# A change to a kernel

A Trainium2 kernel in raw Bass for eight cores. Each change is traced through the code before it is run; then its result is given, and at the end why.

## The inputs

From the reference program:

~~~python
kernel_name = 'mk_seq_postln_d1_jaxref_1024_518ee9'
def setup_inputs(seed: int = 0):
    np.random.seed(seed)
    _w = jnp.asarray
    def _L0_attn_setup():
        import jax, jax.numpy as jnp
        import numpy as np
        GAMMA = 0.9
        SCALE_BASE = 512.0
        def _xpos(x, downscale=False):
            B, L, D = x.shape
            half = D // 2
            scale_vec = (jnp.arange(0, D, 2, dtype=jnp.float32) + 0.4 * D) / (1.4 * D)
            power = jnp.arange(L, dtype=jnp.float32) / SCALE_BASE
            scale = scale_vec[None, :] ** power[:, None]
            if downscale:
                scale = 1.0 / scale
            inv_freq = 1.0 / 10000.0 ** (jnp.arange(half, dtype=jnp.float32) / half)
            sinusoid = jnp.arange(L, dtype=jnp.float32)[:, None] * inv_freq[None, :]
            sin = jnp.repeat(jnp.sin(sinusoid) * scale, 2, axis=-1)
            cos = jnp.repeat(jnp.cos(sinusoid) * scale, 2, axis=-1)
            x_even = x[..., 0::2]
            x_odd = x[..., 1::2]
            rot = jnp.stack((-x_odd, x_even), axis=-1).reshape(x.shape)
            return x * cos + rot * sin
        def _get_D(seq_len):
            n = jnp.arange(seq_len, dtype=jnp.float32)[:, None]
            m = jnp.arange(seq_len, dtype=jnp.float32)[None, :]
            D = GAMMA ** jnp.abs(n - m)
            return D
        key = jax.random.key(seed)
        k1, k2, k3, k4 = jax.random.split(key, 4)
        B, L, H, Dh = (8, 2048, 1024, 1024)
        X = jax.random.normal(k1, (B, L, H), dtype=jnp.float32)
        W_Q = jax.random.normal(k2, (H, Dh), dtype=jnp.float32) / H
        W_K = jax.random.normal(k3, (H, Dh), dtype=jnp.float32) / H
        W_V = jax.random.normal(k4, (H, Dh), dtype=jnp.float32) / H
        return {'X': X, 'W_Q': W_Q, 'W_K': W_K, 'W_V': W_V}
    _L0_attn_in = _L0_attn_setup()
    def _L0_ffn_setup():
        import jax, jax.numpy as jnp
        import numpy as np
        D_MODEL = 1024
        D_FF = 4096
        NUM_EXPERTS = 8
        TOP_K = 2
        BATCH = 4
        SEQ = 2048
        key = jax.random.key(seed)
        ks = jax.random.split(key, 8)
        s = 0.02
        x = jax.random.normal(ks[0], (BATCH, SEQ, D_MODEL), dtype=jnp.float32)
        router_w = jax.random.normal(ks[1], (D_MODEL, NUM_EXPERTS), dtype=jnp.float32) * s
        router_b = jnp.zeros((NUM_EXPERTS,), dtype=jnp.float32)
        W1 = jax.random.normal(ks[2], (NUM_EXPERTS, D_MODEL, D_FF), dtype=jnp.float32) * s
        b1 = jnp.zeros((NUM_EXPERTS, D_FF), dtype=jnp.float32)
        W2 = jax.random.normal(ks[3], (NUM_EXPERTS, D_FF, D_MODEL), dtype=jnp.float32) * s
        b2 = jnp.zeros((NUM_EXPERTS, D_MODEL), dtype=jnp.float32)
        return {'x': x, 'router_w': router_w, 'router_b': router_b, 'W1': W1, 'b1': b1, 'W2': W2, 'b2': b2}
    _L0_ffn_in = _L0_ffn_setup()
    _d = {
        "L0_attn_X": _L0_attn_in["X"],
        "L0_attn_W_Q": _L0_attn_in["W_Q"],
        "L0_attn_W_K": _L0_attn_in["W_K"],
        "L0_attn_W_V": _L0_attn_in["W_V"],
        "L0_ffn_router_w": _L0_ffn_in["router_w"],
        "L0_ffn_router_b": _L0_ffn_in["router_b"],
        "L0_ffn_W1": _L0_ffn_in["W1"],
        "L0_ffn_b1": _L0_ffn_in["b1"],
        "L0_ffn_W2": _L0_ffn_in["W2"],
        "L0_ffn_b2": _L0_ffn_in["b2"],
    }
    _x0 = _d["L0_attn_X"]
    _d["L0_attn_X"] = jax.random.normal(jax.random.fold_in(jax.random.key(seed), 1), (8, 4096, 1024), dtype=_x0.dtype)
    del _x0
    return _d
~~~

## The kernel

This version passes the check below. Parts that the changes do not touch are left out, as marked.

~~~python
import contextlib
import itertools
import numpy as np
import ml_dtypes
import concourse.bass as bass
import concourse.mybir as mybir
from concourse.bass_utils import run_bass_kernel_spmd
F32 = mybir.dt.float32
BF16 = mybir.dt.bfloat16
I32 = mybir.dt.int32
U32 = mybir.dt.uint32
AF = mybir.ActivationFunctionType
ALU = mybir.AluOpType
AX = mybir.AxisListType.X
L = 4096
D = 1024
DC = 8
TC = 32
NQ = 32
DFF = 4096
FC = 32
NE = 8
BAND = 384
GW = 2 * BAND + 128
TT = 256
NTILE = 2 * L // TT + NE - 1
SEG = L
NSLOT = NE * SEG + TT
FAR = 1048576.0
K_IOTA, K_THR, K_TILE, K_BASE, K_COL, K_TOK, K_ONE = 0, 8, 23, 62, 70, 72, 104
K_ALL = 112
GAMMA = 0.9
EPS = 1e-5
# ... lines 34 to 51 left out
    part = np.arange(128, dtype=np.float32)[:, None]
# ... lines 53 to 61 left out
def win_chunks(t):
    return max(0, t - BAND // 128), min(TC, t + 1 + BAND // 128)
class Steps:
    def __init__(self):
        self.n = 0
    def up(self):
        self.n += 1
        return self.n
def build():
    nc = bass.Bass("TRN2", target_bir_lowering=False)
    xt = nc.dram_tensor("xt", [D, L], F32, kind="ExternalInput").ap()
    xtok = nc.dram_tensor("xtok", [L, D], F32, kind="ExternalInput").ap()
    wq_d = nc.dram_tensor("wq", [128, DC * D], F32, kind="ExternalInput").ap()
    wk_d = nc.dram_tensor("wk", [4 * 128, 2048], F32, kind="ExternalInput").ap()
    wv_d = nc.dram_tensor("wv", [2 * 128, 4096], F32, kind="ExternalInput").ap()
    cq_d = nc.dram_tensor("cq", [512, L], F32, kind="ExternalInput").ap()
    sq_d = nc.dram_tensor("sq", [512, L], F32, kind="ExternalInput").ap()
    ck_d = nc.dram_tensor("ck", [512, L], F32, kind="ExternalInput").ap()
    sk_d = nc.dram_tensor("sk", [512, L], F32, kind="ExternalInput").ap()
    g_d = nc.dram_tensor("gband", [128, GW], F32, kind="ExternalInput").ap()
    sm_d = nc.dram_tensor("small", [128, 384], BF16, kind="ExternalInput").ap()
    k_d = nc.dram_tensor("consts", [128, K_ALL], F32, kind="ExternalInput").ap()
    empty_d = nc.dram_tensor("empty", [NSLOT, 4], I32, kind="ExternalInput").ap()
    rw_d = nc.dram_tensor("rw", [D, NE], F32, kind="ExternalInput").ap()
    rbb_d = nc.dram_tensor("rbb", [128, NE], F32, kind="ExternalInput").ap()
    wa_d = [nc.dram_tensor(f"wa{j}", [NE * 128, 2048], F32, kind="ExternalInput").ap() for j in range(4)]
    wf_d = [None] + [nc.dram_tensor(f"wf{j}", [NE * 128, 8192], F32, kind="ExternalInput").ap() for j in range(1, 8)]
    b1_d = nc.dram_tensor("b1", [NE * 128, FC], F32, kind="ExternalInput").ap()
    b2_d = nc.dram_tensor("b2", [NE, D], F32, kind="ExternalInput").ap()
    out_d = nc.dram_tensor("out", [L, D], F32, kind="ExternalOutput").ap()
    wb_d = nc.dram_tensor("wb", [NE * 128, 8192], BF16, kind="Internal").ap()
    x2k_d = nc.dram_tensor("x2k_s", [L, D], BF16, kind="Internal").ap()
    slot_d = nc.dram_tensor("slot_s", [NSLOT, 4], I32, kind="Internal").ap()
    SB_BASE = 18432
    SB_LIMIT = 229376 - 256
    class Bump:
        def __init__(self, base):
            self.off = base
        def sb(self, name, shape, dtype):
            self.off = (self.off + 31) & ~31
            t = nc.alloc_sbuf_tensor_at(name, shape, dtype, offset=self.off)
            self.off += int(np.prod(shape[1:])) * (2 if dtype == BF16 else 4)
            assert self.off <= SB_LIMIT, (name, self.off)
            return t
    P = Bump(SB_BASE)
# ... lines 107 to 140 left out
    wix_s = P.sb("wix_s", [128, NTILE], I32)
# ... lines 142 to 147 left out
    A = Bump(persist_end)
# ... lines 149 to 151 left out
    Z = Bump(kv_end)
# ... lines 153 to 160 left out
    Z = Bump(kv_end)
# ... lines 162 to 172 left out
    rsc_s = Z.sb("rsc_s", [128, 1024], F32)
    pb_s = Z.sb("pb_s", [128, GW], BF16)
    pt_s = Z.sb("pt_s", [128, 7 * 128], BF16)
    g_s = Z.sb("g_s", [128, GW], F32)
    xr_s = [Z.sb(f"xr{i}", [128, D], F32) for i in range(2)]
    Z = Bump(persist_end)
    w2_s = [Z.sb(f"w2g{g}", [128, 8192], BF16) for g in range(4)]
    w1_s = [Z.sb(f"w1g{g}", [128, 8192], BF16) for g in range(4)]
    assert Z.off == kv_end
    xg_s = [Z.sb(f"xg{i}", [128, 2 * D], BF16) for i in range(3)]
    ag_s = Z.sb("ag_s", [128, 2 * D], F32)
    h_s = Z.sb("h_s", [128, FC * TT], BF16)
    xT_s = [Z.sb(f"xT{i}", [128, DC * TT], BF16) for i in range(2)]
    b2_s = Z.sb("b2_s", [128, D], F32)
    yv_s = Z.sb("yv_s", [128, 2 * D], F32)
    on_s = Z.sb("on_s", [128, 2 * D], F32)
    psA = nc.alloc_psum_tensor("psA", [128, 1024], F32)
    psA2 = nc.alloc_psum_tensor("psA2", [128, 1024], F32)
    psB = nc.alloc_psum_tensor("psB", [128, 1024], F32)
    psT = nc.alloc_psum_tensor("psT", [128, 1024], BF16)
    psC = nc.alloc_psum_tensor("psC", [128, 512], F32)
    stack = contextlib.ExitStack()
    sem = lambda name: stack.enter_context(nc.semaphore(name))
    with stack:
# ... lines 197 to 248 left out
        zero_done = sem("zero_done")
        wb_wr = sem("wb_wr")
        sl_ld = [sem(f"sl_ld{i}") for i in range(5)]
        xg_ld = [sem(f"xg_ld{i}") for i in range(3)]
        b1_ld = [sem(f"b1_ld{i}") for i in range(2)]
        b2_ld = sem("b2_ld")
        wa_ld = [sem(f"wa_ld{k}") for k in range(4)]
        w1_ld = [sem(f"w1_ld{g}") for g in range(4)]
        w2_ld = [sem(f"w2_ld{g}") for g in range(4)]
        ag_ld = sem("ag_ld")
        xT_ps = sem("xT_ps")
        xT_cp = sem("xT_cp")
        h_ps = sem("h_ps")
        h_done = sem("h_done")
        y_ps = sem("y_ps")
        w2_half = sem("w2_half")
        ab_done = sem("ab_done")
        yv_done = sem("yv_done")
# ... lines 267 to 271 left out
        def kv_order(tb):
            idx = range(4 * tb, 4 * tb + 4)
            if tb in (0, 7):
                return [("k", i) for i in idx] + [("v", i) for i in idx]
            return [(kind, i) for i in idx for kind in ("k", "v")]
        def sp_kv(e):
            for idx in range(32):
# ... lines 279 to 282 left out
                if idx == 0:
                    e.wait_ge(xsl_ld[0], 16)
                e.dma_start(out=cs_s[sl][:, 0:512], in_=ck_d[row, col]).then_inc(cs_ld[sl], 16)
                e.dma_start(out=cs_s[sl][:, 512:1024], in_=sk_d[row, col]).then_inc(cs_ld[sl], 16)
                if idx == 8:
                    e.dma_start(out=sm_s[:], in_=sm_d).then_inc(pre_ld, 16)
# ... lines 289 to 291 left out
        def sp_turns(e, t):
            sl = t % 2
            tok = slice(t * 128, (t + 1) * 128)
            if t >= 2:
                e.wait_ge(q_rot, 2 * (t - 1))
            e.dma_start(out=cqs_s[sl][:].rearrange("p (c n) -> p c n", n=128),
                        in_=cq_d.rearrange("(c p) n -> p c n", p=128)[:, :, tok]).then_inc(cqs_ld[sl], 16)
            e.dma_start(out=sqs_s[sl][:].rearrange("p (c n) -> p c n", n=128),
                        in_=sq_d.rearrange("(c p) n -> p c n", p=128)[:, :, tok]).then_inc(cqs_ld[sl], 16)
        def sp_rows(e, t):
            if t >= 2:
                e.wait_ge(v1_add, t - 1)
            e.dma_start(out=xr_s[t % 2][:], in_=xtok[t * 128:(t + 1) * 128, :]).then_inc(xr_ld[t % 2], 16)
# ... lines 305 to 325 left out
        def _(e):
            sp_kv(e)
            sp_attention(e)
            e.wait_ge(out_wr, 32 * NTILE)
        def pool_slab(e, tb):
            if tb >= 2:
                e.wait_ge(v_ps, 4 * (tb - 1))
                e.wait_ge(k_ps, 8 * (tb - 1))
            e.dma_start(out=xsl_s[tb % 2][:].rearrange("p (c n) -> p c n", n=512),
                        in_=xt.rearrange("(c p) n -> p c n", p=128)[:, :, tb * 512:(tb + 1) * 512]
                        ).then_inc(xsl_ld[tb % 2], 16)
        def pool_kv(e):
            pool_slab(e, 0)
            for i in range(4):
                e.dma_start(out=wk_s[i][:], in_=wk_d[i * 128:(i + 1) * 128, :]).then_inc(wk_ld[i], 16)
            for i in range(2):
                e.dma_start(out=wv_s[i][:], in_=wv_d[i * 128:(i + 1) * 128, :]).then_inc(wv_ld[i], 16)
            pool_slab(e, 1)
            e.dma_start(out=rwb_s[:].rearrange("p (c e) -> p c e", e=NE),
                        in_=rw_d.rearrange("(c p) e -> p c e", p=128)).then_inc(rw_ld, 16)
            for tb in range(2, 8):
                pool_slab(e, tb)
        bound = {}
        def pool_tile_load(e, t):
            if t >= 2:
                e.wait_ge(q_ps, t - 1)
            e.dma_start(out=xq_s[t % 2][:].rearrange("p (c n) -> p c n", n=128),
                        in_=xt.rearrange("(c p) n -> p c n", p=128)[:, :, t * 128:(t + 1) * 128]
                        ).then_inc(xq_ld[t % 2], 16)
        def pool_scatter(e, u):
            sl = u % 4
            e.wait_ge(si_done, u + 1)
            e.wait_ge(pay_done, u + 1)
            if u == 0:
                e.wait_ge(empty_wr, 16)
            for k in range(2):
                e.indirect_dma_start(slot_d, bass.IndirectOffsetOnAxis(si_s[sl][:, k:k + 1], 0),
                                     pay_s[sl][:, 4 * k:4 * k + 4], None).then_inc(slot_wr[sl], 16)
        def pool_attention(e):
# ... lines 365 to 370 left out
            for t in range(NQ + 3):
                if t + 2 < NQ:
                    pool_tile_load(e, t + 2)
                if t >= 3:
                    pool_scatter(e, t - 3)
                if t < NQ:
                    rows, part = slice(t // 4 * 128, (t // 4 + 1) * 128), slice(t % 4 * 2048, (t % 4 + 1) * 2048)
                    e.dma_start(out=wb_d[rows, part], in_=wf_d[7][rows, part]).then_inc(wb_wr, 16)
                for g in range(3):
                    k = t - (8 * g + 12)
                    if 0 <= k < 4:
                        e.wait_ge(pv_ps, 8 * g + 11)
                        part = slice(k * 2048, (k + 1) * 2048)
                        if g == 0:
                            e.dma_start(out=w1_s[0][:, part], in_=wa_d[k][0:128, :]).then_inc(wa_ld[k], 16)
                        else:
                            e.dma_start(out=w1_s[g][:, part], in_=wf_d[g][0:128, part]).then_inc(w1_ld[g], 16)
                if t == NQ - 1:
                    e.wait_ge(q_ps, NQ)
                    for i in range(3):
                        z = e.memset(xg_s[i][:], 0.0)
                    z.then_inc(zero_done, 1)
                    e.wait_ge(s_ps, 4 * NQ)
                    for g in range(2):
                        e.dma_start(out=w2_s[g][:], in_=wf_d[4 + g][0:128, :]).then_inc(w2_ld[g], 16)
        def pool_slots(e, i):
            if i >= 5:
                e.wait_ge(out_wr, 32 * (i - 4))
            for h in range(2):
                at = slix0_s[:, h:h + 1] if i == 0 else slix_s[:, 2 * i + h:2 * i + h + 1]
                e.indirect_dma_start(sl_s[i % 5][:, 4 * h:4 * h + 4], None, slot_d,
                                     bass.IndirectOffsetOnAxis(at, 0)
                                     ).then_inc(sl_ld[i % 5], 16)
        def pool_tokens(e, i):
            e.wait_ge(sl_ld[i % 5], 32 * (i // 5 + 1))
            if i >= 3:
                e.wait_ge(xT_ps, 2 * (i - 2))
                e.wait_ge(ag_fill, 2 * (i - 2))
            for h in range(2):
                e.indirect_dma_start(xg_s[i % 3][:, h * D:(h + 1) * D], None, x2k_d,
                                     bass.IndirectOffsetOnAxis(sl_s[i % 5][:, 4 * h:4 * h + 1], 0),
                                     bounds_check=bound["token"], oob_is_err=False).then_inc(xg_ld[i % 3], 16)
        def pool_first_bias(e, i):
            if i >= 2:
                e.wait_ge(h_done, FC * (i - 1))
            e.indirect_dma_start(b1_s[i % 2][:], None, b1_d, bass.IndirectOffsetOnAxis(bix_s[:, i:i + 1], 0),
                                 bounds_check=bound["weight"], oob_is_err=False).then_inc(b1_ld[i % 2], 16)
        def pool_second_bias(e, i):
            if i >= 1:
                e.wait_ge(ab_done, 2 * i)
            e.indirect_dma_start(b2_s[:], None, b2_d, bass.IndirectOffsetOnAxis(eix_s[:, i:i + 1], 0),
                                 bounds_check=bound["expert"], oob_is_err=False).then_inc(b2_ld, 16)
        def pool_w1_quarter(e, i, k):
            e.wait_ge(h_ps, 16 * (i - 1) + k + 1)
            e.indirect_dma_start(w1_s[0][:, k * 2048:(k + 1) * 2048], None, wa_d[k],
                                 bass.IndirectOffsetOnAxis(wix_s[:, i:i + 1], 0),
                                 bounds_check=bound["weight"], oob_is_err=False).then_inc(wa_ld[k], 16)
        def pool_w1(e, i, g):
            e.wait_ge(h_ps, 16 * (i - 1) + 4 * g + 4)
            e.indirect_dma_start(w1_s[g][:], None, wf_d[g], bass.IndirectOffsetOnAxis(wix_s[:, i:i + 1], 0),
                                 bounds_check=bound["weight"], oob_is_err=False).then_inc(w1_ld[g], 16)
        def pool_w2(e, i, g):
            if g % 2 == 0:
                e.wait_ge(w2_half, 2 * (i - 1) + g // 2 + 1)
            else:
                e.wait_ge(y_ps, 4 * (i - 1) + g + 1)
            w = wf_d[4 + g] if g < 3 else wb_d
            e.indirect_dma_start(w2_s[g][:], None, w, bass.IndirectOffsetOnAxis(wix_s[:, i:i + 1], 0),
                                 bounds_check=bound["weight"], oob_is_err=False).then_inc(w2_ld[g], 16)
        def pool_rows_out(e, i, h):
            e.wait_ge(out_done, 2 * i + h + 1)
            e.indirect_dma_start(out_d, bass.IndirectOffsetOnAxis(sl_s[i % 5][:, 4 * h:4 * h + 1], 0),
                                 on_s[:, h * D:(h + 1) * D], None,
                                 bounds_check=bound["token"], oob_is_err=False).then_inc(out_wr, 16)
        def pool_sums_in(e, i):
            if i >= 1:
                e.wait_ge(out_wr, 32 * i)
            for h in range(2):
                e.wait_ge(ag_fill, 2 * i + h + 1)
                e.indirect_dma_start(ag_s[:, h * D:(h + 1) * D], None, out_d,
                                     bass.IndirectOffsetOnAxis(sl_s[i % 5][:, 4 * h + 2:4 * h + 3], 0),
                                     bounds_check=bound["token"], oob_is_err=False).then_inc(ag_ld, 16)
        def pool_experts(e):
            e.wait_ge(slix0_done, 2)
# ... lines 455 to 460 left out
            bound["weight"] = e.to_reg(NE * 128 - 1)
            bound["expert"] = e.to_reg(NE - 1)
            pool_slots(e, 0)
            pool_tokens(e, 0)
            e.wait_ge(slix_done, 2)
            pool_slots(e, 1)
            e.wait_ge(map_done, 3)
            pool_first_bias(e, 0)
            pool_tokens(e, 1)
            pool_slots(e, 2)
            e.wait_ge(pv_ps, NQ)
            e.dma_start(out=w1_s[3][:], in_=wf_d[3][0:128, :]).then_inc(w1_ld[3], 16)
            e.dma_start(out=w2_s[2][:], in_=wf_d[6][0:128, :]).then_inc(w2_ld[2], 16)
            e.wait_ge(wb_wr, 16 * NQ)
            e.dma_start(out=w2_s[3][:], in_=wb_d[0:128, :]).then_inc(w2_ld[3], 16)
            for i in range(NTILE):
                more = i + 1 < NTILE
                if i >= 1:
                    pool_w2(e, i, 3)
                if i + 2 < NTILE:
                    pool_tokens(e, i + 2)
                if more:
                    pool_first_bias(e, i + 1)
                    for k in range(4):
                        pool_w1_quarter(e, i + 1, k)
                if i >= 1:
                    pool_rows_out(e, i - 1, 0)
                    pool_rows_out(e, i - 1, 1)
                if more:
                    pool_w1(e, i + 1, 1)
                pool_second_bias(e, i)
                pool_sums_in(e, i)
                if more:
                    pool_w1(e, i + 1, 2)
                    pool_w1(e, i + 1, 3)
                if i + 3 < NTILE:
                    pool_slots(e, i + 3)
                if more:
                    for g in range(3):
                        pool_w2(e, i + 1, g)
            pool_rows_out(e, NTILE - 1, 0)
            pool_rows_out(e, NTILE - 1, 1)
        @block.gpsimd
        def _(e):
            pool_kv(e)
            pool_attention(e)
            pool_experts(e)
# ... lines 508 to 536 left out
        def pe_kv(e):
            for tb in range(8):
                e.wait_ge(xsl_ld[tb % 2], 16 * (tb // 2 + 1))
                for kind, idx in kv_order(tb):
                    if kind == "k":
                        pe_key(e, idx)
                    else:
                        pe_value(e, idx)
# ... lines 545 to 560 left out
        def pe_probs_transpose(e, t):
            lo, hi = win_chunks(t)
            e.wait_ge(pb_done, t + 1)
            if t == 0:
                e.wait_ge(pre_ld, 48)
            if t >= 2:
                e.wait_ge(x2t_cp, t - 1 if t < NQ - 1 else NQ - 1)
            for i in range(hi - lo):
                tr = e.transpose(psT[:, i * 128:(i + 1) * 128], pb_s[:, i * 128:(i + 1) * 128], id_s)
            tr.then_inc(pt_ps, 1)
        def pe_pv(e, t):
            lo, hi = win_chunks(t)
            e.wait_ge(q_free, min(t + 3, NQ))
            e.wait_ge(pt_cp, t + 1)
            for i in range(hi - lo):
                for nb in range(2):
                    mm = e.matmul(psB[:, nb * 512:(nb + 1) * 512], pt_s[:, i * 128:(i + 1) * 128],
                                  v_s[lo + i][:, nb * 512:(nb + 1) * 512],
                                  start=(i == 0), stop=(i == hi - lo - 1))
            mm.then_inc(pv_ps, 1)
# ... lines 581 to 597 left out
        def pe_x2_transpose(e, t):
            e.wait_ge(x2k_done, t + 1)
            e.wait_ge(pt_cp, min(t + 2, NQ) if t != NQ - 2 else NQ - 1)
            for c in range(DC):
                tr = e.transpose(psT[:, c * 128:(c + 1) * 128], x2k_t[t % 2][:, c * 128:(c + 1) * 128], id_s)
            tr.then_inc(x2_ps, 1)
        def pe_rank(e, u):
            e.wait_ge(oh_done, u + 1)
            e.wait_ge(lg_up, u + 1)
            if u >= 1:
                e.wait_ge(base_up, u)
            e.matmul(psC[:, 8:16], below_s, ohb_s[u % 4][:], start=True, stop=True)
            e.matmul(psC[:, 16:24], every_s, ohb_s[u % 4][:], start=True, stop=True).then_inc(rank_ps, 1)
        def pe_router(e, u):
            e.wait_ge(x2t_cp, u + 1)
            if u == 0:
                e.wait_ge(rw_ld, 16)
            if u >= 1:
                e.wait_ge(base_up, u)
            for di in range(DC):
                mm = e.matmul(psC[:, 0:NE], x2t_t[u % 2][:, di * 128:(di + 1) * 128],
                              rwb_s[:, di * NE:(di + 1) * NE], start=(di == 0), stop=(di == DC - 1))
            mm.then_inc(r_ps, 1)
# ... lines 621 to 648 left out
        def pe_tokens(e, i, h):
            e.wait_ge(xg_ld[i % 3], 32 * (i // 3 + 1))
            e.wait_ge(x2t_cp, NQ)
            if 2 * i + h >= 1:
                e.wait_ge(xT_cp, 2 * i + h)
            for c in range(DC):
                tr = e.transpose(psT[:, c * 128:(c + 1) * 128],
                                 xg_s[i % 3][:, h * D + c * 128:h * D + (c + 1) * 128], id_s)
            tr.then_inc(xT_ps, 1)
        def pe_first(e, i, g):
            if g >= 1:
                e.wait_ge(w1_ld[g], 16 * (i + 1) + (48 if g < 3 else 0))
            for k in range(4):
                if g == 0:
                    e.wait_ge(wa_ld[k], 16 * (i + 1))
                n = 16 * i + 4 * g + k
                ps = psA if n % 4 < 2 else psA2
                if n >= 4:
                    e.wait_ge(h_done, 2 * (n - 3))
                for b in range(2):
                    for di in range(DC):
                        mm = e.matmul(ps[:, (n % 2) * 512 + b * TT:(n % 2) * 512 + (b + 1) * TT],
                                      w1_s[g][:, k * 2048 + di * 256 + b * 128:k * 2048 + di * 256 + (b + 1) * 128],
                                      xT_s[i % 2][:, di * TT:(di + 1) * TT],
                                      start=(di == 0), stop=(di == DC - 1))
                mm.then_inc(h_ps, 1)
        def pe_second(e, i, nb, kh, h):
            c, g = 4 * i + 2 * nb + h, 2 * nb + kh
            if kh == 0 and c >= 2:
                e.wait_ge(yv_done, c - 1)
            if h == 0:
                e.wait_ge(w2_ld[g], 16 * (i + 1))
            for fc in range(16 * kh, 16 * kh + 16):
                if nb == 0 and h == 0:
                    e.wait_ge(h_done, FC * i + fc + 1)
                mm = e.matmul(psB[:, h * 512:(h + 1) * 512],
                              h_s[:, fc * TT + h * 128:fc * TT + (h + 1) * 128],
                              w2_s[g][:, (fc % 16) * 512:(fc % 16 + 1) * 512],
                              start=(fc == 0), stop=(fc == FC - 1))
            if kh == 1:
                mm.then_inc(y_ps, 1)
            elif h == 1:
                mm.then_inc(w2_half, 1)
        def pe_experts(e):
            e.wait_ge(exp_done, 4 * NQ)
# ... lines 694 to 707 left out
        def _(e):
            pe_kv(e)
            pe_attention(e)
            pe_experts(e)
        v = Steps()
        def dve_value(e, idx):
            ps = psA2 if idx % 2 == 0 else psB
            e.wait_ge(v_ps, idx + 1)
            e.tensor_copy(v_s[idx][:], ps[:]).then_inc(v_cp, 1)
        def dve_key(e, idx):
# ... lines 718 to 729 left out
            e.wait_ge(dve, v.up())
            e.tensor_sub(kt_s[pr][:, col], t1, t2).then_inc(k_rot, 1)
            e.wait_ge(k_rot, 2 * idx + 1)
            e.tensor_mul(t1, ko, Ct).then_inc(dve, 1)
            v.up()
            e.tensor_mul(t2, ke, St).then_inc(dve, 1)
            e.wait_ge(dve, v.up())
            e.tensor_add(kt_s[pr + 4][:, col], t1, t2).then_inc(k_rot, 1)
        def dve_kv(e):
            for tb in range(8):
                order = kv_order(tb)
                if tb in (0, 7):
                    order = [order[i] for i in (0, 1, 2, 4, 3, 5, 6, 7)]
                else:
                    order = [order[i ^ 1] for i in range(8)]
                for kind, idx in order:
                    if kind == "k":
                        dve_key(e, idx)
                    else:
                        dve_value(e, idx)
# ... lines 750 to 789 left out
        def dve_ln1(e, t):
            e.wait_ge(pv_ps, t + 1)
            e.wait_ge(xr_ld[t % 2], 16 * (t // 2 + 1))
            if t >= 1:
                e.wait_ge(x2k_done, t)
            e.tensor_add(v1_s[:], psB[:], xr_s[t % 2][:]).then_inc(v1_add, 1)
            e.wait_ge(v1_add, t + 1)
            dve_norm(e, v1_s[:], t, -0.5)
        def dve_max(e, t, q):
            ps = psA if q % 2 == 0 else psA2
            e.wait_ge(s_ps, 4 * t + q + 1)
            if t >= 1 and q == 0:
                e.wait_ge(eq_done, t)
            e.reduce_max(mq_s[:, q:q + 1], ps[:], axis=AX, negate=True).then_inc(m_done, 1)
        def dve_least(e, t):
            a, b, mn = s1_s[:, 0:1], s1_s[:, 1:2], s1_s[:, 2:3]
            e.wait_ge(m_done, 4 * t + 4)
            e.tensor_tensor(a, mq_s[:, 0:1], mq_s[:, 1:2], ALU.min).then_inc(dve, 1)
            v.up()
            e.tensor_tensor(b, mq_s[:, 2:3], mq_s[:, 3:4], ALU.min).then_inc(dve, 1)
            e.wait_ge(dve, v.up())
            e.tensor_tensor(mn, a, b, ALU.min).then_inc(dve, 1)
            e.wait_ge(dve, v.up())
            e.tensor_scalar(dq_s[:], mq_s[:], -1.0, mn, op0=ALU.mult, op1=ALU.add).then_inc(dq_done, 1)
        def dve_probs(e, t):
# ... lines 815 to 817 left out
            e.wait_ge(dve, v.up())
            e.reduce_sum(zz, t4, axis=AX).then_inc(dve, 1)
            e.wait_ge(dve, v.up())
            e.reciprocal(rz, zz).then_inc(dve, 1)
# ... lines 822 to 837 left out
        def dve_choose(e, u):
# ... lines 839 to 844 left out
            if u == 0:
                e.wait_ge(pre_ld, 48)
            e.tensor_add(lg_s[:], psC[:, 0:NE], rbb_s[:]).then_inc(lg_up, 1)
            e.wait_ge(lg_up, u + 1)
            e.max(mx_s[:], lg_s[:]).then_inc(dve, 1)
# ... lines 850 to 886 left out
        def dve_place(e, u):
# ... lines 888 to 900 left out
            e.wait_ge(dve, v.n)
            e.reduce_sum(rk_s[:], pr_s[:].rearrange("p (k x) -> p k x", x=8), axis=AX).then_inc(dve, 1)
            e.wait_ge(dve, v.up())
            if u >= 4:
                e.wait_ge(slot_wr[sl], 32 * (u // 4))
            e.tensor_copy(si_s[sl][:], rk_s[:]).then_inc(si_done, 1)
        def dve_map(e):
# ... lines 908 to 914 left out
            e.wait_ge(dve, v.up())
            e.reduce_sum(n_s[:], gt_s[:, 0:120].rearrange("p (x k) -> p x k", k=15), axis=AX).then_inc(dve, 1)
            e.wait_ge(dve, v.up())
            e.tensor_scalar(nt_s[:], n_s[:], 1.0, None, op0=ALU.add).then_inc(dve, 1)
# ... lines 919 to 925 left out
            e.wait_ge(dve, v.up())
            e.reduce_sum(ei_s[:], over, axis=AX).then_inc(dve, 1)
            e.wait_ge(dve, v.up())
            e.tensor_tensor(over, over, nt_s[:].unsqueeze(1).broadcast_to([128, NTILE, 8]), ALU.mult).then_inc(dve, 1)
            e.wait_ge(dve, v.up())
            e.reduce_sum(st_s[:], over, axis=AX).then_inc(dve, 1)
            e.wait_ge(dve, v.up())
            e.tensor_sub(st_s[:], tile, st_s[:]).then_inc(dve, 1)
# ... lines 934 to 937 left out
            e.wait_ge(dve, v.up())
            e.tensor_scalar(row_s[:], row_s[:], float(NE * SEG), None, op0=ALU.min).then_inc(dve, 1)
            v.up()
            e.tensor_scalar(ei_s[:], ei_s[:], float(NE - 1), None, op0=ALU.min).then_inc(dve, 1)
            e.wait_ge(dve, v.up())
            for h in range(2):
# ... lines 944 to 948 left out
            e.tensor_copy(bix_s[:], row_s[:]).then_inc(map_done, 1)
            e.tensor_copy(wix_s[:, 0:1], row_s[:, 0:1]).then_inc(dve, 1)
            v.up()
            e.tensor_copy(eix_s[:, 0:1], ei_s[:, 0:1]).then_inc(dve, 1)
# ... lines 953 to 957 left out
            e.tensor_add(eix_s[:, 1:NTILE], st_s[:, 1:NTILE], ei_s[:, 1:NTILE]).then_inc(map_done, 1)
            e.tensor_add(wix_s[:, 1:NTILE], st_s[:, 1:NTILE], row_s[:, 1:NTILE]).then_inc(map_done, 1)
        def dve_attention(e):
            e.wait_ge(pre_ld, 48)
# ... lines 962 to 991 left out
        def dve_tokens(e, i, h):
            e.wait_ge(xT_ps, 2 * i + h + 1)
            if i >= 2:
                e.wait_ge(h_ps, 16 * (i - 1))
            e.tensor_copy(xT_s[i % 2][:].rearrange("p (c n) -> p c n", n=TT)[:, :, h * 128:(h + 1) * 128],
                          psT[:].rearrange("p (c n) -> p c n", n=128)).then_inc(xT_cp, 1)
        def dve_fill(e, i):
            e.wait_ge(xg_ld[i % 3], 32 * (i // 3 + 1))
            if i == 0:
                e.wait_ge(zero_done, 1)
                e.wait_ge(pt_ps, NQ)
            else:
                e.wait_ge(sum_done, 2 * i)
            for h in range(2):
                e.tensor_copy(ag_s[:, h * D:(h + 1) * D], xg_s[i % 3][:, h * D:(h + 1) * D]).then_inc(ag_fill, 1)
        def dve_weigh(e, i, j):
            nb, h = j // 2, j % 2
            e.wait_ge(y_ps, 4 * i + j + 1)
            if j == 0 and i >= 1:
                e.wait_ge(out_done, 2 * i)
            gate = sl_s[i % 5][:, 4 * h + 1:4 * h + 2].bitcast(F32)
            cols = slice(h * D + nb * 512, h * D + (nb + 1) * 512)
            e.tensor_scalar(yv_s[:, cols], psB[:, h * 512:(h + 1) * 512], gate, None,
                            op0=ALU.mult).then_inc(yv_done, 1)
        def dve_sum(e, i, h):
            if h == 0:
                e.wait_ge(ag_ld, 32 * (i + 1))
                e.wait_ge(b2_ld, 16 * (i + 1))
            gate = sl_s[i % 5][:, 4 * h + 1:4 * h + 2].bitcast(F32)
            a, y = ag_s[:, h * D:(h + 1) * D], yv_s[:, h * D:(h + 1) * D]
            e.scalar_tensor_tensor(a, b2_s[:], gate, a, op0=ALU.mult, op1=ALU.add).then_inc(ab_done, 1)
            e.wait_ge(ab_done, 2 * i + h + 1)
            e.wait_ge(yv_done, 4 * i + h + 3)
            e.tensor_add(y, y, a).then_inc(sum_done, 1)
        def dve_tile_norm(e, i, h):
            e.wait_ge(sum_done, 2 * i + h + 1)
            dve_norm(e, yv_s[:, h * D:(h + 1) * D], NQ + 2 * i + h, sl_s[i % 5][:, 4 * h + 3:4 * h + 4].bitcast(F32))
# ... lines 1029 to 1045 left out
        def _(e):
            dve_kv(e)
            dve_attention(e)
            dve_experts(e)
        a_ = Steps()
        def act_kv(e):
            for idx in range(32):
                if idx >= 2:
                    e.wait_ge(k_rot, 2 * (idx - 1))
                for half in range(2):
                    e.wait_ge(k_ps, 2 * idx + half + 1)
                    cols = slice(half * 512, (half + 1) * 512)
                    e.copy(kf_s[idx % 2][:, cols], psA[:, cols]).then_inc(kf_cp, 1)
        def act_norm(e, vbuf, dst, done, i, half):
            e.wait_ge(vep_done, i + 1)
            e.activation(s1_s[:, 10:11], s1_s[:, 13:14], AF.Ln).then_inc(act, 1)
            e.wait_ge(act, a_.up())
            if i >= 1:
                e.wait_ge(nmr_done, i)
            e.activation(s1_s[:, 11:12], s1_s[:, 10:11], AF.Exp, scale=half).then_inc(rstd_done, 1)
            e.wait_ge(rstd_done, i + 1)
            e.wait_ge(nmr_done, i + 1)
            e.activation(dst, vbuf, AF.Identity, bias=s1_s[:, 12:13], scale=s1_s[:, 11:12]).then_inc(done, 1)
        def act_exp(e, t, q):
            ps = psA if q % 2 == 0 else psA2
            e.wait_ge(m_done, 4 * t + q + 1)
            if t >= 1 and q == 0:
                e.wait_ge(pb_done, t)
            e.activation(exp_s[:, q * 1024:(q + 1) * 1024], ps[:], AF.Exp, bias=mq_s[:, q:q + 1],
                         accum_out=zq_s[:, q:q + 1]).then_inc(exp_done, 1)
        def act_choose(e, u):
            e.wait_ge(nd_done, u + 1)
            e.activation(ga_s[:, 1:2], ga_s[:, 0:1], AF.Exp).then_inc(e2_done, 1)
        def act_rest(e, t):
            e.wait_ge(dq_done, t + 1)
            e.wait_ge(exp_done, 4 * t + 4)
            e.activation(eq_s[:], dq_s[:], AF.Exp).then_inc(eq_done, 1)
        def act_probs_copy(e, u):
            lo, hi = win_chunks(u)
            e.wait_ge(pt_ps, u + 1)
            if u >= 1:
                e.wait_ge(pv_ps, u)
            e.copy(pt_s[:, 0:(hi - lo) * 128], psT[:, 0:(hi - lo) * 128]).then_inc(pt_cp, 1)
        def act_x2t_copy(e, u):
            e.wait_ge(x2_ps, u + 1)
            if u >= 2:
                e.wait_ge(r_ps, u - 1)
            e.copy(x2t_t[u % 2][:], psT[:]).then_inc(x2t_cp, 1)
        def act_ln1(e, u):
            e.wait_ge(v1_add, u + 1)
            if u >= 2:
                e.wait_ge(x2k_wr[u % 2], 16 * (u // 2))
                e.wait_ge(x2_ps, u - 1)
            act_norm(e, v1_s[:], x2k_t[u % 2][:], x2k_done, u, -0.5)
# ... lines 1100 to 1124 left out
        def act_tile_norm(e, i, h):
            if h == 0 and i >= 1:
                e.wait_ge(out_wr, 32 * i)
            act_norm(e, yv_s[:, h * D:(h + 1) * D], on_s[:, h * D:(h + 1) * D], out_done, NQ + 2 * i + h,
                     sl_s[i % 5][:, 4 * h + 3:4 * h + 4].bitcast(F32))
        def act_experts(e):
            for i in range(NTILE):
                e.wait_ge(b1_ld[i % 2], 16 * (i // 2 + 1))
                if i >= 1:
                    e.wait_ge(y_ps, 4 * i)
                for fc in range(FC):
                    n, b = 16 * i + fc // 2, fc % 2
                    ps = psA if n % 4 < 2 else psA2
                    e.wait_ge(h_ps, n + 1)
                    e.activation(h_s[:, fc * TT:(fc + 1) * TT],
                                 ps[:, (n % 2) * 512 + b * TT:(n % 2) * 512 + (b + 1) * TT], AF.Relu,
# ... lines 1141 to 1146 left out
        def _(e):
            act_kv(e)
            act_attention(e)
            act_experts(e)
    return nc
def kernel(L0_attn_X, L0_attn_W_Q, L0_attn_W_K, L0_attn_W_V,
# ... lines 1153 to 1158 left out
    wk_p = np.ascontiguousarray(
        np.asarray(L0_attn_W_K, f32)[:, perm].reshape(DC, 128, 2, 4, 128).transpose(3, 1, 0, 2, 4)).reshape(512, 2048)
    wv = np.ascontiguousarray(
        np.asarray(L0_attn_W_V, f32).reshape(DC, 128, 2, 512).transpose(2, 1, 0, 3)).reshape(256, 4096)
    rbb = np.ascontiguousarray(np.broadcast_to(
        np.asarray(L0_ffn_router_b, f32)[None, :], (128, NE)))
    w1 = np.asarray(L0_ffn_W1, f32).reshape(NE, DC, 128, 4, 4, 256).transpose(3, 0, 2, 4, 1, 5).reshape(
        4, NE, 128, 4, 2048)
    w2 = np.asarray(L0_ffn_W2, f32).reshape(NE, 2, 16, 128, 2, 512).transpose(4, 1, 0, 3, 2, 5).reshape(
        4, NE, 128, 16, 512)
    wf = [np.ascontiguousarray(w[j]).reshape(NE * 128, 8192) for w in (w1, w2) for j in range(4)]
    wa = [np.ascontiguousarray(w1[0, :, :, j]).reshape(NE * 128, 2048) for j in range(4)]
    b1 = np.ascontiguousarray(
        np.asarray(L0_ffn_b1, f32).reshape(NE, FC, 128).transpose(0, 2, 1)).reshape(NE * 128, FC)
    b2 = np.ascontiguousarray(np.asarray(L0_ffn_b2, f32))
    rw = np.ascontiguousarray(np.asarray(L0_ffn_router_w, f32))
    X = np.asarray(L0_attn_X, f32)
    nc = build()
    in_maps = []
    for b in range(8):
        xb = np.ascontiguousarray(X[b])
        in_maps.append({
            "xt": np.ascontiguousarray(xb.T), "xtok": xb,
            "wq": wq_p, "wk": wk_p, "wv": wv,
            "cq": cq, "sq": sq, "ck": ck, "sk": sk, "gband": g,
            "small": small, "consts": consts, "empty": empty, "rw": rw, "rbb": rbb,
            "b1": b1, "b2": b2, **{f"wf{j}": wf[j] for j in range(1, 8)}, **{f"wa{j}": wa[j] for j in range(4)},
        })
    res = run_bass_kernel_spmd(nc, in_maps, core_ids=list(range(8)))
    return np.stack([res.results[b]["out"] for b in range(8)], axis=0)
~~~

## The check

Each version is built for the chip and then run in the instruction-level simulator with its race detector on. The run must end, and the outputs must be finite and agree with the reference within bounds. A version can fail by a data race, a semaphore race, a deadlock, NaN or inf, wrong values, a read of memory that it has not written, or a refusal by the build. The simulator fills memory that was never written with NaN and refuses most reads of bytes that still belong to an earlier tile.

## Change 1, to the kernel above

~~~diff
--- before.py
+++ after.py
@@ -84,8 +84,12 @@
     empty_d = nc.dram_tensor("empty", [NSLOT, 4], I32, kind="ExternalInput").ap()
     rw_d = nc.dram_tensor("rw", [D, NE], F32, kind="ExternalInput").ap()
     rbb_d = nc.dram_tensor("rbb", [128, NE], F32, kind="ExternalInput").ap()
-    wa_d = [nc.dram_tensor(f"wa{j}", [NE * 128, 2048], F32, kind="ExternalInput").ap() for j in range(4)]
-    wf_d = [None] + [nc.dram_tensor(f"wf{j}", [NE * 128, 8192], F32, kind="ExternalInput").ap() for j in range(1, 8)]
+    wa_d = [nc.dram_tensor(f"wa{j}", [NE * 128, 4096], F32, kind="ExternalInput").ap() for j in range(2)]
+    wb1_d = nc.dram_tensor("wb1", [NE * 128, 8192], F32, kind="ExternalInput").ap()
+    wcd_d = nc.dram_tensor("wcd", [NE * 128, 16384], F32, kind="ExternalInput").ap()
+    w2ab_d = nc.dram_tensor("w2ab", [NE * 128, 16384], F32, kind="ExternalInput").ap()
+    w2c_d = nc.dram_tensor("w2c", [NE * 128, 8192], F32, kind="ExternalInput").ap()
+    w2d_d = nc.dram_tensor("w2d", [NE * 128, 8192], F32, kind="ExternalInput").ap()
     b1_d = nc.dram_tensor("b1", [NE * 128, FC], F32, kind="ExternalInput").ap()
     b2_d = nc.dram_tensor("b2", [NE, D], F32, kind="ExternalInput").ap()
     out_d = nc.dram_tensor("out", [L, D], F32, kind="ExternalOutput").ap()
@@ -176,8 +180,11 @@
     g_s = Z.sb("g_s", [128, GW], F32)
     xr_s = [Z.sb(f"xr{i}", [128, D], F32) for i in range(2)]
     Z = Bump(persist_end)
-    w2_s = [Z.sb(f"w2g{g}", [128, 8192], BF16) for g in range(4)]
-    w1_s = [Z.sb(f"w1g{g}", [128, 8192], BF16) for g in range(4)]
+    w2ab_s = Z.sb("w2ab_s", [128, 16384], BF16)
+    w2_s = [w2ab_s[:, 0:8192], w2ab_s[:, 8192:16384]] + [Z.sb(f"w2g{g}", [128, 8192], BF16)[:] for g in (2, 3)]
+    w1_s = [Z.sb(f"w1g{g}", [128, 8192], BF16)[:] for g in (0, 1)]
+    w1cd_s = Z.sb("w1cd_s", [128, 16384], BF16)
+    w1_s += [w1cd_s[:, 0:8192], w1cd_s[:, 8192:16384]]
     assert Z.off == kv_end
     xg_s = [Z.sb(f"xg{i}", [128, 2 * D], BF16) for i in range(3)]
     ag_s = Z.sb("ag_s", [128, 2 * D], F32)
@@ -252,9 +259,13 @@
         xg_ld = [sem(f"xg_ld{i}") for i in range(3)]
         b1_ld = [sem(f"b1_ld{i}") for i in range(2)]
         b2_ld = sem("b2_ld")
-        wa_ld = [sem(f"wa_ld{k}") for k in range(4)]
-        w1_ld = [sem(f"w1_ld{g}") for g in range(4)]
-        w2_ld = [sem(f"w2_ld{g}") for g in range(4)]
+        wa_ld = [sem(f"wa_ld{k}") for k in range(2)]
+        wb1_ld = sem("wb1_ld")
+        wcd_ld = sem("wcd_ld")
+        w1d_ld = sem("w1d_ld")
+        w2ab_ld = sem("w2ab_ld")
+        w2c_ld = sem("w2c_ld")
+        w2d_ld = sem("w2d_ld")
         ag_ld = sem("ag_ld")
         xT_ps = sem("xT_ps")
         xT_cp = sem("xT_cp")
@@ -375,24 +386,26 @@
                     pool_scatter(e, t - 3)
                 if t < NQ:
                     rows, part = slice(t // 4 * 128, (t // 4 + 1) * 128), slice(t % 4 * 2048, (t % 4 + 1) * 2048)
-                    e.dma_start(out=wb_d[rows, part], in_=wf_d[7][rows, part]).then_inc(wb_wr, 16)
+                    e.dma_start(out=wb_d[rows, part], in_=w2d_d[rows, part]).then_inc(wb_wr, 16)
                 for g in range(3):
                     k = t - (8 * g + 12)
                     if 0 <= k < 4:
                         e.wait_ge(pv_ps, 8 * g + 11)
                         part = slice(k * 2048, (k + 1) * 2048)
                         if g == 0:
-                            e.dma_start(out=w1_s[0][:, part], in_=wa_d[k][0:128, :]).then_inc(wa_ld[k], 16)
+                            col = slice(k % 2 * 2048, (k % 2 + 1) * 2048)
+                            e.dma_start(out=w1_s[0][:, part], in_=wa_d[k // 2][0:128, col]).then_inc(wa_ld[k // 2], 16)
+                        elif g == 1:
+                            e.dma_start(out=w1_s[1][:, part], in_=wb1_d[0:128, part]).then_inc(wb1_ld, 16)
                         else:
-                            e.dma_start(out=w1_s[g][:, part], in_=wf_d[g][0:128, part]).then_inc(w1_ld[g], 16)
+                            e.dma_start(out=w1_s[2][:, part], in_=wcd_d[0:128, part]).then_inc(wcd_ld, 16)
                 if t == NQ - 1:
                     e.wait_ge(q_ps, NQ)
                     for i in range(3):
                         z = e.memset(xg_s[i][:], 0.0)
                     z.then_inc(zero_done, 1)
                     e.wait_ge(s_ps, 4 * NQ)
-                    for g in range(2):
-                        e.dma_start(out=w2_s[g][:], in_=wf_d[4 + g][0:128, :]).then_inc(w2_ld[g], 16)
+                    e.dma_start(out=w2ab_s[:], in_=w2ab_d[0:128, :]).then_inc(w2ab_ld, 16)
         def pool_slots(e, i):
             if i >= 5:
                 e.wait_ge(out_wr, 32 * (i - 4))
@@ -420,23 +433,31 @@
                 e.wait_ge(ab_done, 2 * i)
             e.indirect_dma_start(b2_s[:], None, b2_d, bass.IndirectOffsetOnAxis(eix_s[:, i:i + 1], 0),
                                  bounds_check=bound["expert"], oob_is_err=False).then_inc(b2_ld, 16)
-        def pool_w1_quarter(e, i, k):
-            e.wait_ge(h_ps, 16 * (i - 1) + k + 1)
-            e.indirect_dma_start(w1_s[0][:, k * 2048:(k + 1) * 2048], None, wa_d[k],
+        def pool_w1a(e, i, k):
+            e.wait_ge(h_ps, 16 * (i - 1) + 2 * (k + 1))
+            e.indirect_dma_start(w1_s[0][:, k * 4096:(k + 1) * 4096], None, wa_d[k],
                                  bass.IndirectOffsetOnAxis(wix_s[:, i:i + 1], 0),
                                  bounds_check=bound["weight"], oob_is_err=False).then_inc(wa_ld[k], 16)
-        def pool_w1(e, i, g):
-            e.wait_ge(h_ps, 16 * (i - 1) + 4 * g + 4)
-            e.indirect_dma_start(w1_s[g][:], None, wf_d[g], bass.IndirectOffsetOnAxis(wix_s[:, i:i + 1], 0),
-                                 bounds_check=bound["weight"], oob_is_err=False).then_inc(w1_ld[g], 16)
-        def pool_w2(e, i, g):
-            if g % 2 == 0:
-                e.wait_ge(w2_half, 2 * (i - 1) + g // 2 + 1)
-            else:
-                e.wait_ge(y_ps, 4 * (i - 1) + g + 1)
-            w = wf_d[4 + g] if g < 3 else wb_d
-            e.indirect_dma_start(w2_s[g][:], None, w, bass.IndirectOffsetOnAxis(wix_s[:, i:i + 1], 0),
-                                 bounds_check=bound["weight"], oob_is_err=False).then_inc(w2_ld[g], 16)
+        def pool_w1b(e, i):
+            e.wait_ge(h_ps, 16 * (i - 1) + 8)
+            e.indirect_dma_start(w1_s[1], None, wb1_d, bass.IndirectOffsetOnAxis(wix_s[:, i:i + 1], 0),
+                                 bounds_check=bound["weight"], oob_is_err=False).then_inc(wb1_ld, 16)
+        def pool_w1cd(e, i):
+            e.wait_ge(h_ps, 16 * (i - 1) + 16)
+            e.indirect_dma_start(w1cd_s[:], None, wcd_d, bass.IndirectOffsetOnAxis(wix_s[:, i:i + 1], 0),
+                                 bounds_check=bound["weight"], oob_is_err=False).then_inc(wcd_ld, 16)
+        def pool_w2ab(e, i):
+            e.wait_ge(y_ps, 4 * (i - 1) + 2)
+            e.indirect_dma_start(w2ab_s[:], None, w2ab_d, bass.IndirectOffsetOnAxis(wix_s[:, i:i + 1], 0),
+                                 bounds_check=bound["weight"], oob_is_err=False).then_inc(w2ab_ld, 16)
+        def pool_w2c(e, i):
+            e.wait_ge(w2_half, 2 * i)
+            e.indirect_dma_start(w2_s[2], None, w2c_d, bass.IndirectOffsetOnAxis(wix_s[:, i:i + 1], 0),
+                                 bounds_check=bound["weight"], oob_is_err=False).then_inc(w2c_ld, 16)
+        def pool_w2d(e, i):
+            e.wait_ge(y_ps, 4 * i)
+            e.indirect_dma_start(w2_s[3], None, wb_d, bass.IndirectOffsetOnAxis(wix_s[:, i:i + 1], 0),
+                                 bounds_check=bound["weight"], oob_is_err=False).then_inc(w2d_ld, 16)
         def pool_rows_out(e, i, h):
             e.wait_ge(out_done, 2 * i + h + 1)
             e.indirect_dma_start(out_d, bass.IndirectOffsetOnAxis(sl_s[i % 5][:, 4 * h:4 * h + 1], 0),
@@ -469,35 +490,34 @@
             pool_tokens(e, 1)
             pool_slots(e, 2)
             e.wait_ge(pv_ps, NQ)
-            e.dma_start(out=w1_s[3][:], in_=wf_d[3][0:128, :]).then_inc(w1_ld[3], 16)
-            e.dma_start(out=w2_s[2][:], in_=wf_d[6][0:128, :]).then_inc(w2_ld[2], 16)
+            e.dma_start(out=w1_s[3][:], in_=wcd_d[0:128, 8192:16384]).then_inc(w1d_ld, 16)
+            e.dma_start(out=w2_s[2], in_=w2c_d[0:128, :]).then_inc(w2c_ld, 16)
             e.wait_ge(wb_wr, 16 * NQ)
-            e.dma_start(out=w2_s[3][:], in_=wb_d[0:128, :]).then_inc(w2_ld[3], 16)
+            e.dma_start(out=w2_s[3], in_=wb_d[0:128, :]).then_inc(w2d_ld, 16)
             for i in range(NTILE):
                 more = i + 1 < NTILE
                 if i >= 1:
-                    pool_w2(e, i, 3)
+                    pool_w2d(e, i)
                 if i + 2 < NTILE:
                     pool_tokens(e, i + 2)
                 if more:
                     pool_first_bias(e, i + 1)
-                    for k in range(4):
-                        pool_w1_quarter(e, i + 1, k)
+                    for k in range(2):
+                        pool_w1a(e, i + 1, k)
                 if i >= 1:
                     pool_rows_out(e, i - 1, 0)
                     pool_rows_out(e, i - 1, 1)
                 if more:
-                    pool_w1(e, i + 1, 1)
+                    pool_w1b(e, i + 1)
                 pool_second_bias(e, i)
                 pool_sums_in(e, i)
                 if more:
-                    pool_w1(e, i + 1, 2)
-                    pool_w1(e, i + 1, 3)
+                    pool_w1cd(e, i + 1)
                 if i + 3 < NTILE:
                     pool_slots(e, i + 3)
                 if more:
-                    for g in range(3):
-                        pool_w2(e, i + 1, g)
+                    pool_w2ab(e, i + 1)
+                    pool_w2c(e, i + 1)
             pool_rows_out(e, NTILE - 1, 0)
             pool_rows_out(e, NTILE - 1, 1)
         @block.gpsimd
@@ -656,11 +676,15 @@
                                  xg_s[i % 3][:, h * D + c * 128:h * D + (c + 1) * 128], id_s)
             tr.then_inc(xT_ps, 1)
         def pe_first(e, i, g):
-            if g >= 1:
-                e.wait_ge(w1_ld[g], 16 * (i + 1) + (48 if g < 3 else 0))
+            if g == 1:
+                e.wait_ge(wb1_ld, 64 + 16 * i)
+            if g == 2:
+                e.wait_ge(wcd_ld, 64 + 16 * i)
+            if g == 3 and i == 0:
+                e.wait_ge(w1d_ld, 16)
             for k in range(4):
-                if g == 0:
-                    e.wait_ge(wa_ld[k], 16 * (i + 1))
+                if g == 0 and k % 2 == 0:
+                    e.wait_ge(wa_ld[k // 2], 32 + 16 * i)
                 n = 16 * i + 4 * g + k
                 ps = psA if n % 4 < 2 else psA2
                 if n >= 4:
@@ -676,8 +700,8 @@
             c, g = 4 * i + 2 * nb + h, 2 * nb + kh
             if kh == 0 and c >= 2:
                 e.wait_ge(yv_done, c - 1)
-            if h == 0:
-                e.wait_ge(w2_ld[g], 16 * (i + 1))
+            if h == 0 and g != 1:
+                e.wait_ge((w2ab_ld, None, w2c_ld, w2d_ld)[g], 16 * (i + 1))
             for fc in range(16 * kh, 16 * kh + 16):
                 if nb == 0 and h == 0:
                     e.wait_ge(h_done, FC * i + fc + 1)
@@ -1167,7 +1191,9 @@
     w2 = np.asarray(L0_ffn_W2, f32).reshape(NE, 2, 16, 128, 2, 512).transpose(4, 1, 0, 3, 2, 5).reshape(
         4, NE, 128, 16, 512)
     wf = [np.ascontiguousarray(w[j]).reshape(NE * 128, 8192) for w in (w1, w2) for j in range(4)]
-    wa = [np.ascontiguousarray(w1[0, :, :, j]).reshape(NE * 128, 2048) for j in range(4)]
+    pairs = lambda a, j: np.concatenate([a[j], a[j + 1]], axis=1)
+    wa = [np.ascontiguousarray(wf[0][:, j * 4096:(j + 1) * 4096]) for j in range(2)]
+    wcd, w2ab = pairs(wf, 2), pairs(wf, 4)
     b1 = np.ascontiguousarray(
         np.asarray(L0_ffn_b1, f32).reshape(NE, FC, 128).transpose(0, 2, 1)).reshape(NE * 128, FC)
     b2 = np.ascontiguousarray(np.asarray(L0_ffn_b2, f32))
@@ -1182,7 +1208,8 @@
             "wq": wq_p, "wk": wk_p, "wv": wv,
             "cq": cq, "sq": sq, "ck": ck, "sk": sk, "gband": g,
             "small": small, "consts": consts, "empty": empty, "rw": rw, "rbb": rbb,
-            "b1": b1, "b2": b2, **{f"wf{j}": wf[j] for j in range(1, 8)}, **{f"wa{j}": wa[j] for j in range(4)},
+            "b1": b1, "b2": b2, **{f"wa{j}": wa[j] for j in range(2)},
+            "wb1": wf[1], "wcd": wcd, "w2ab": w2ab, "w2c": wf[6], "w2d": wf[7],
         })
     res = run_bass_kernel_spmd(nc, in_maps, core_ids=list(range(8)))
     return np.stack([res.results[b]["out"] for b in range(8)], axis=0)
~~~

### Trace

1. Hunks in the diff's order.
- DRAM inputs: `wa_d` becomes two tensors of [1024, 4096]. `wf_d` is replaced by `wb1_d`, `wcd_d` (16384 wide), `w2ab_d` (16384 wide), `w2c_d` and `w2d_d`.
- SBUF: `w2ab_s` and `w1cd_s` are 16384-wide tiles, and `w1_s` and `w2_s` become lists of access patterns.
- Semaphores: twelve (`wa_ld`, `w1_ld`, `w2_ld`) become eight.
- Pool prefetch in `pool_attention`: new sources and new semaphores.
- Pool reload functions: eleven per tile become six, with `pool_w1a`, `pool_w1b`, `pool_w1cd`, `pool_w2ab`, `pool_w2c` and `pool_w2d`.
- `pool_experts`: prefetch of `w1_s[3]`, `w2_s[2]` and `w2_s[3]`, and a new call order.
- `pe_first` and `pe_second`: new waits.
- Host: `wa`, `wcd`, `w2ab` and the input map.

2. SBUF layout. Old order after `persist_end`: w2g0 to w2g3, then w1g0 to w1g3, each 16384 B per partition. New order: `w2ab_s` at 32768 B, w2g2, w2g3, w1g0, w1g1, then `w1cd_s` at 32768 B. The sum is 32768 + 2·16384 + 2·16384 + 32768 = 131072 B, equal to 8·16384. Every group keeps its old address, so `assert Z.off == kv_end` still holds, and the overlay on the attention buffers is byte for byte the old one.

3. Do the list elements work as operands? `w2ab_s[:, 8192:16384]` is an AP, and `w2_s[g][:, (fc % 16) * 512:...]` slices it again. The program slices APs elsewhere: `wk_d` is an `.ap()` and is sliced in `wk_d[i * 128:(i + 1) * 128, :]`. For g = 1 the slice ends at 8192 within the half, so it stays inside `w2ab_s`. Partitions come from dim 0 with all 128 rows, which is legal.

4. Host contents. `wf[0]` has columns k·2048 for part k; `wa[j]` is columns j·4096 to (j+1)·4096, parts 2j and 2j+1. `pairs(wf, 2)` puts `wf[2]` in columns 0:8192 and `wf[3]` in 8192:16384, rows unchanged. `pairs(wf, 4)` does the same for 4 and 5. `w2c` is `wf[6]` and `w2d` is `wf[7]`. All declared inputs appear in the map under matching names: wa0, wa1, wb1, wcd, w2ab, w2c, w2d.

5. Prefetch of expert 0. For g = 0, t = 12..15 gives k = 0..3. k = 3: destination columns 6144:8192, source `wa_d[1][0:128, 2048:4096]`, part 3. `wa_ld[0]` and `wa_ld[1]` each reach 32. g = 1 takes t = 20..23, and `wb1_ld` reaches 64. g = 2 takes t = 28..31 with `wcd_d[0:128, part]`, part at most 8192, so `wf[2]`; `wcd_ld` reaches 64. The guard `e.wait_ge(pv_ps, 8 * g + 11)` is unchanged for the same bytes. `w2ab_s` is loaded after `s_ps` at 128, as both of its halves were. `w1_s[3]` takes columns 8192:16384 after `pv_ps` at 32 and raises `w1d_ld`. `w2c_ld` and `w2d_ld` reach 16.

6. PE waits for W1 at i = 0: `wa_ld[k // 2]` at 32 for k = 0 and 2, `wb1_ld` at 64, `wcd_ld` at 64, `w1d_ld` at 16. Each is the full sum of all DMAs issued so far on that semaphore. Could a partial set of completions, or a later DMA, fill one early? The Trainium skill's DMA page warns that two DMAs in flight sharing a semaphore can fill a lower count; here each wait asks for the total, and the next increment needs step 7's `h_ps` count, which follows that wait. No lower threshold is awaited.

7. W1 overwrites, with tile argument i = 1. `pool_w1a(1, 0)` waits `h_ps` at 2: n = 0 and 1 read columns 0:4096. `pool_w1a(1, 1)` waits at 4, covering n = 2 and 3. `pool_w1b` waits 8, covering n = 4..7. `pool_w1cd` waits 16, covering n = 8..15, both halves. The increment sits on the last matmul, and the Trainium skill's TensorE page says matmuls complete in program order. The prefetch writes of both halves of `w1cd_s` are also ordered before it: PE passed `wcd_ld` 64 and `w1d_ld` 16 before n = 12.

8. Is the missing wait for g = 3 at i ≥ 1 safe? At i = 1, `wcd_ld` reaches 80 = 64 + 16 only when the one DMA over all 16384 columns has landed. PE takes that wait at g = 2 before g = 3, provided `pe_experts` calls groups in order; that body is left out. The counts `n` and the ascending `h_ps` waits on ACT require the ascending order, so the wait comes first. A middle trip i = 20 waits 384 = 64 + 20·16; the last, i = 38, waits 672 after 38 reloads. `wa_ld` at i = 38 needs 32 + 608 = 640, also exact.

9. W2. `pool_w2ab(i+1)` waits `y_ps` at 4i + 2. In `pe_second`, `y_ps` rises at kh = 1 for each h, so 4i + 2 is both h of nb = 0 with both g = 0 and g = 1 read. `pool_w2c(i+1)` waits `w2_half` at 2(i+1), the nb = 1, kh = 0 pass of tile i. `pool_w2d(i)` waits `y_ps` at 4i, the end of tile i − 1. These equal the old formulas for g = 1, 2 and 3. The removed earlier wait for g = 0 is weaker than 4i + 2.

10. `if h == 0 and g != 1` drops the wait at g = 1. The g = 0 wait on `w2ab_ld` at 16(i+1) covers both halves and comes earlier in PE's stream, since the kh = 1 matmuls accumulate (`start=(fc == 0)`) after kh = 0. For i = 0 the one prefetch gives 16; each reload adds 16. The tuple index at g = 0, 2, 3 gives real semaphores and never None.

11. Can Pool's later waits deadlock? Iteration i: `pool_w1a` waits `h_ps` 16i + 2 and 16i + 4, and 16i + 4 was already the last old quarter wait. `pool_w1b` is unchanged. `pool_w1cd` waits 16i + 16 where the old pair waited 12 then 16 with only group 2's reload between them. `pool_w2ab` waits 4i + 2, where the old sequence went through 2i + 1 halves and then the same 4i + 2. Does PE need a delayed load to reach these counts? 16i + 16 needs only tile i's W1, and `y_ps` 4i + 2 only tile i's `w2ab_s`. Both were issued one iteration earlier, so no cycle forms.

12. Skipped reloads. `wix_s` with `bounds_check=bound["weight"]` at 1023 and `oob_is_err=False` can leave a row unwritten. All new tensors have 1024 rows, and all weight loads of a tile use the same column, so kept and replaced groups stay consistent across merged tiles.

13. Widest DMA: a row is 16384 fp32 = 65536 B read and 32768 B written. The cast is issued on GpSimd, which the Trainium skill requires. The skill's 65,535-descriptor ceiling is for HWDGE, and it speaks of trouble with rows longer than 64 KiB; this row is exactly 64 KiB. For an indirect row of that size on the Pool queue, the Trainium skill does not say. It remains the one unclosed risk, with no printed line showing a refusal.

14. Weighing: no fault was found in counts, bytes or order. The riskiest new access is PE's read of `w1_s[3]` for i ≥ 1 without its own wait; `e.wait_ge(wcd_ld, 64 + 16 * i)` closes it. The forecast is that the version passes, with a small reserve for the 64 KiB rows.

Verdict before the run: it passes the check (chance of passing: 85 in 100).

### Result

The version passed the check. It also gave the right result on a Trainium2 chip.

## Why change 1 passed

A near version failed with a data race:

~~~text
RaceCondition: Single-core race (core 0)
WRITE(w2g2_175) without proper synchronization with prior op READ(w2g2_175) which is PE instruction #6685, but this WRITE is only synchronized with PE instructions through #6684. The current op is SDMA packets on SWDGE queue 0 (qPoolDynamic) engines 0,1,2,3,4,5,6,7,8,9,10,11,12,13,14,15 (#184 on engine 0).
Prior Instruction I-9772 :  PE Matmult out=[dt.float32@psB_set:[[1024, 128], [1, 512]]] in=[dt.bfloat16@w2g2_175_set:[[8192, 128], [1, 512]], dt.bfloat16@h_s_184_set:[[8192, 128], [1, 128]]] start_tensor_calc=True stop_tensor_calc=False tile_size=(128, 128) tile_position=(0, 0) 
[cut]
~~~

From that version to this one:

~~~diff
--- before.py
+++ after.py
@@ -452,5 +452,5 @@
                                  bounds_check=bound["weight"], oob_is_err=False).then_inc(w2ab_ld, 16)
         def pool_w2c(e, i):
-            e.wait_ge(w2_half, i)
+            e.wait_ge(w2_half, 2 * i)
             e.indirect_dma_start(w2_s[2], None, w2c_d, bass.IndirectOffsetOnAxis(wix_s[:, i:i + 1], 0),
                                  bounds_check=bound["weight"], oob_is_err=False).then_inc(w2c_ld, 16)
~~~

`pool_w2c` writes `w2_s[2]` for the next tile, so PE must first finish every read of that group. In `pe_second`, `w2_half` rises once per `nb`, at `kh == 0` and `h == 1`: two counts per tile. Group 2 is `nb = 1, kh = 0`, so its last read in tile i − 1 gives count 2i, exactly what `e.wait_ge(w2_half, 2 * i)` asks. For the first reload, i = 1, that is 2.

The near version waited for i. At i = 1 that is 1, which group 0's reads alone meet. Pool had just passed `e.wait_ge(y_ps, 4 * (i - 1) + 2)` in `pool_w2ab`, which covers PE through `nb = 0`. The message fits: the write to `w2g2_175` is ordered through PE #6684 only, and the unprotected read is #6685, a matmul with `start_tensor_calc=True`. That is `fc == 0`, likely the first read of group 2. The trip is likely i = 1, which the message does not name.

The deciding rule comes from the code: an overwrite from another engine needs a wait for a count that covers the last read. The Trainium skill's TensorE page adds that matmuls complete in program order, so one increment on the last matmul covers the earlier ones.

The trace in hindsight. The forecast was right. Step 9 decided it: `w2_half` at 2(i+1) is the `nb = 1, kh = 0` pass of tile i.

Step 1, "eleven per tile become six": eleven loads become seven, because `pool_w1a` runs twice; the functions go from three to six. Also in step 1, "a new call order": `pool_experts` keeps the old order of calls, with neighbouring loads merged.

Step 11, "16i + 16 needs only tile i's W1": PE also waits `h_done`, and ACT's activations wait `b1_ld` and `e.wait_ge(y_ps, 4 * i)`, thus tile i − 1's W2 as well. "`y_ps` 4i + 2 only tile i's `w2ab_s`": `pe_second` also waits `h_done` and `yv_done`.

Step 8 rested on the left-out `pe_experts` for group order. The result settles step 13's doubt about 64 KiB indirect rows for this program, in the simulator and by the correct chip run.

To carry over. When per-group reload helpers are rewritten as separate functions, recompute each wait from how many increments one tile makes, and check that the awaited count covers the last read of the overwritten buffer, not just the preceding group.
